# A change to a kernel

A Trainium2 kernel in raw Bass. Each change is traced through the code before it is run; then its result is given, and at the end why.

## The inputs

From the reference program:

~~~python
kernel_name = 'mk_sandwich_d1_jaxref_r4_043234'
_drawn_inputs = setup_inputs
def setup_inputs(seed: int=0):
    np.random.seed(seed)
    _w = jnp.asarray
    def _L0_attn_setup():
        import jax, jax.numpy as jnp
        import numpy as np
        D_MODEL = 256
        N_HEADS = 32
        HEAD_DIM = D_MODEL // N_HEADS
        EPS = 1e-05
        key = jax.random.key(seed)
        ks = jax.random.split(key, 6)
        B, S = (2, 512)
        scale = 1.0 / np.sqrt(D_MODEL)
        return {'x': jax.random.normal(ks[0], (B, S, D_MODEL), dtype=jnp.float32), 'Wqkv_w': jax.random.normal(ks[1], (3 * D_MODEL, D_MODEL), dtype=jnp.float32) * scale, 'Wqkv_b': jax.random.normal(ks[2], (3 * D_MODEL,), dtype=jnp.float32) * 0.01, 'gn_w': jnp.ones((D_MODEL,), dtype=jnp.float32), 'gn_b': jnp.zeros((D_MODEL,), dtype=jnp.float32), 'out_w': jax.random.normal(ks[3], (D_MODEL, D_MODEL), dtype=jnp.float32) * scale, 'out_b': jax.random.normal(ks[4], (D_MODEL,), dtype=jnp.float32) * 0.01}
    _L0_attn_in = _L0_attn_setup()
    def _L0_ffn_setup():
        import jax, jax.numpy as jnp
        import numpy as np
        TOP_K = 2
        def _ffn(x, gw, uw, dw):
            return jax.nn.silu(x @ gw.T) * (x @ uw.T) @ dw.T
        key = jax.random.key(seed)
        ks = jax.random.split(key, 8)
        w = lambda k, shape: jax.random.normal(k, shape, jnp.float32) * 0.02
        return dict(x=jax.random.normal(ks[0], (4, 512, 256), jnp.float32), gate_w=w(ks[1], (8, 256)), expert_gate=w(ks[2], (8, 704, 256)), expert_up=w(ks[3], (8, 704, 256)), expert_down=w(ks[4], (8, 256, 704)), shared_gate=w(ks[5], (704, 256)), shared_up=w(ks[6], (704, 256)), shared_down=w(ks[7], (256, 704)))
    _L0_ffn_in = _L0_ffn_setup()
    _d = {'L0_attn_x': _L0_attn_in['x'], 'L0_attn_Wqkv_w': _L0_attn_in['Wqkv_w'], 'L0_attn_Wqkv_b': _L0_attn_in['Wqkv_b'], 'L0_attn_gn_w': _L0_attn_in['gn_w'], 'L0_attn_gn_b': _L0_attn_in['gn_b'], 'L0_attn_out_w': _L0_attn_in['out_w'], 'L0_attn_out_b': _L0_attn_in['out_b'], 'L0_ffn_gate_w': _L0_ffn_in['gate_w'], 'L0_ffn_expert_gate': _L0_ffn_in['expert_gate'], 'L0_ffn_expert_up': _L0_ffn_in['expert_up'], 'L0_ffn_expert_down': _L0_ffn_in['expert_down'], 'L0_ffn_shared_gate': _L0_ffn_in['shared_gate'], 'L0_ffn_shared_up': _L0_ffn_in['shared_up'], 'L0_ffn_shared_down': _L0_ffn_in['shared_down']}
    _x0 = _d['L0_attn_x']
    _d['L0_attn_x'] = jax.random.normal(jax.random.fold_in(jax.random.key(seed), 1), (8, 512, 256), dtype=_x0.dtype)
    del _x0
    return _d
def setup_inputs(seed=0):
    import zlib
    import numpy as np
    out = dict(_drawn_inputs(seed))
    spreads = {'L0_attn_gn_w': (1.0, 0.2), 'L0_attn_gn_b': (0.0, 0.1)}
    factors = {}
    for name, (base, spread) in spreads.items():
        noise = np.random.default_rng([zlib.crc32(name.encode()), seed]).standard_normal(out[name].shape)
        drawn = base * np.exp(spread * noise) if base else spread * noise
        out[name] = jnp.asarray(drawn.astype(out[name].dtype))
    for name, factor in factors.items():
        out[name] = (out[name] * factor).astype(out[name].dtype)
    return out
~~~

## The kernel

This version passes the check below. Parts that the changes do not touch are left out, as marked.

~~~python
from contextlib import ExitStack
import concourse.bass as bass
from concourse import mybir
F32 = mybir.dt.float32
F16 = mybir.dt.float16
I32 = mybir.dt.int32
BF16 = mybir.dt.bfloat16
ALU = mybir.AluOpType
ACT = mybir.ActivationFunctionType
AX = mybir.AxisListType
P = 128
B, S, D = 8, 512, 256
HD = 8
TOK = B * S
NT = S // P
KD = D // P
E = 8
F = 704
FC = 6
GU = 2 * F
GJ = GU // P
TW = 256
TT = TW // P
NTILE = 2 * TOK // TW + E - 1
NCOL = NTILE * TT
NTB = TOK // P
EPS = 1e-5
X_SCALE = 2.0 ** 11
SLOT_GU = 2 * KD * GU
SLOT_DN = FC * 2 * D
NSLOT = E + 1
NPRE = 7
ORDER = [("ctx",), ("G", 0), ("ctx_out",), ("G", 1), ("channel_stats",), ("H", 0), ("group_mean",), ("G", 2), ("H", 1), ("D", 0),
         ("G", 3), ("ln1_stats",), ("H", 2), ("group_var",), ("H", 3), ("ln1_apply",), ("G", 4), ("ctx_norm",), ("D", 1), ("G", 5),
         ("D", 2), ("turn1",), ("out",), ("H", 4), ("turn1_out",), ("G", 6), ("q",), ("G", 7), ("prep_max", 0), ("H", 5), ("lno_stats",),
         ("H", 6), ("lno_apply",), ("D", 3), ("q_out",), ("G", 8), ("x2",), ("H", 7), ("D", 4), ("D", 5), ("kv", 0), ("H", 8),
         ("kv_out", 0), ("ln2_apply",), ("prep_max", 1), ("prep_max", 2), ("G", 9), ("kv", 1), ("rows2",), ("G", 10), ("H", 9),
         ("kv_out", 1), ("kv", 2), ("prep_diag",), ("kv_out", 2), ("H", 10), ("kv", 3), ("prep_spread",), ("kv_out", 3), ("prep_scale",),
         ("D", 6), ("G", 11), ("state",), ("H", 11), ("D", 7), ("state_out",), ("prep", 0), ("D", 8), ("prep", 1), ("prep", 2), ("D", 9),
         ("D", 10), ("prep", 3), ("D", 11), ("logits",), ("logits_out",)]
START = [(-1, "busy", 12), (-1, "ln1_stats"), (-1, "busy", 4), (-1, "ln1_apply"), (-1, "turn1"), (-1, "busy", 14), (-1, "turn1_out"), (-1, "q"), (-1, "q_out"), (-1, "kv", 0),
         (-1, "kv_out", 0), (0, "prep_max", 0), (-1, "kv", 1), (0, "prep_max", 1), (-1, "kv_out", 1), (-1, "kv", 2), (0, "prep_max", 2),
         (-1, "kv_out", 2), (-1, "kv", 3), (0, "prep_diag"), (-1, "kv_out", 3), (-1, "state"), (-1, "state_out"), (0, "ctx"),
         (0, "ctx_out"), (0, "prep_spread"), (0, "channel_stats"), (0, "busy", 9), (0, "ln1_stats"), (0, "group_mean"), (0, "busy", 9), (0, "group_var"),
         (0, "busy", 8), (0, "ln1_apply"), (0, "turn1"), (0, "ctx_norm"), (0, "prep_scale"), (0, "turn1_out"), (0, "prep", 0), (0, "prep", 1), (0, "out"),
         (0, "lno_stats"), (0, "q"), (0, "prep", 2), (0, "lno_apply"), (0, "q_out"), (0, "busy", 10), (0, "kv", 0), (0, "kv_out", 0), (0, "kv", 1),
         (0, "kv_out", 1), (0, "kv", 2), (0, "kv_out", 2), (0, "x2"), (0, "ln2_apply"), (0, "kv", 3), (0, "turn2"), (0, "kv_out", 3),
         (0, "state"), (0, "xhl"), (0, "state_out"), (0, "rows2"), (0, "logits"), (0, "prep", 3), (0, "logits_out")]
PE_FIRST, PE_SECOND = tuple(range(B)), (0, B - 1)
def turned_before(b, by_pe):
    n = sum(c < b for c in by_pe)
    return n, b - n
FIRST_HALF = ("ln1_stats", "ln1_apply", "turn1", "turn1_out", "q", "q_out", "kv", "kv_out", "state", "state_out")
PART_B = ((0, B - 1), (B - 1, B))
PART = tuple((NT * lo, NT * hi) for lo, hi in PART_B)
LAST_ORDER = [("ctx",), ("G", 0), ("ctx_out",), ("G", 1), ("channel_stats",), ("H", 0), ("group_mean",), ("H", 1), ("G", 2), ("group_var",),
# ... lines 57 to 76 stand in the diff
DONE = [min(GROUP * b + 11, NTILE) for b in range(B)]
CTX, GMEAN, GVAR, OUT, TURN1, QU, TURN2, STATE, LOGIT = 0, 2, 3, 4, 6, 8, 14, 16, 17
KV_USES = [10, 11, 12, 13]
BANK = {CTX: 0, CTX + 1: 1, GMEAN: 2, GVAR: 3, OUT: 0, OUT + 1: 1, TURN1: 2, TURN1 + 1: 3, QU: 2, QU + 1: 3,
        10: 0, 11: 1, 12: 2, 13: 3, TURN2: 0, TURN2 + 1: 1, STATE: 2, LOGIT: 3}
USES_FIRST = [TURN1, TURN1 + 1, QU, QU + 1] + KV_USES + [STATE]
USES_SECOND = [CTX, CTX + 1, GMEAN, GVAR, OUT, OUT + 1, TURN2, TURN2 + 1, LOGIT]
TERMS = [(k, hw, hx) for k in range(KD) for hw, hx in ((0, 0), (0, 1), (1, 0))]
USES = {"ctx": (CTX, CTX + 1), "group_mean": (GMEAN,), "group_var": (GVAR,), "out": (OUT, OUT + 1), "turn1": (TURN1, TURN1 + 1), "q": (QU, QU + 1),
        "turn2": (TURN2, TURN2 + 1), "state": (STATE,), "logits": (LOGIT,)}
PROGRAM = [(step[0], step[1:]) for step in START]
PROGRAM += [(b, step) for b in range(1, B - 1) for step in ORDER if b < NPRE or not step[0].startswith("prep")]
PROGRAM += [(B - 1, step) for step in LAST_ORDER]
BANK_USES = [(b, n) for b, step in PROGRAM if not (step[0] == "turn1" and b + 1 not in PE_FIRST or step[0] == "turn2" and b not in PE_SECOND) for n in ((KV_USES[step[1]],) if step[0] == "kv" else USES.get(step[0], ()))]
def build(nc, x_in, gu_in, dn_in, wqkv_in, wout_in, cols_in, out):
    xf = x_in.rearrange("b s d -> (b s) d")
    of = out.rearrange("b s d -> (b s) d")
    with ExitStack() as ctx:
        def sb(name, cols, dt=F32, parts=P):
            return ctx.enter_context(nc.sbuf_tensor(name, [parts, cols], dt))
        def sem(name):
            return ctx.enter_context(nc.semaphore(name))
        xn2_d = nc.dram_tensor("xn2_d", (TOK, D + E), F32, kind="Internal").ap()
        x2_d = nc.dram_tensor("x2_d", (TOK, D), F32, kind="Internal").ap()
        acc_d = nc.dram_tensor("acc_d", (TOK + TT * P, D), F32, kind="Internal").ap()
        wgu = sb("wgu", NSLOT * SLOT_GU, F16)
        wdn = sb("wdn", NSLOT * SLOT_DN, F16)
        att = sb("att", 5120)
        xres = att[:, 0:1024].rearrange("p (t d) -> p t d", t=NT)
        xn = att[:, 1024:2048].rearrange("p (t d) -> p t d", t=NT)
        kv = att[:, 1024:3072].rearrange("p (t c) -> p t c", t=NT)
        orow = att[:, 2048:3072].rearrange("p (t d) -> p t d", t=NT)
        xq = att[:, 3072:4096].bitcast(F16).rearrange("p (h k s) -> p h k s", h=2, k=KD)
        qT = att[:, 4096:5120].rearrange("p (k s) -> p k s", k=KD)
        xhl = sb("xhl", 2 * KD * S, F16)
        spare = wgu[:, (E - 1) * SLOT_GU:E * SLOT_GU]
        xhl_v = [a.rearrange("p (h k s) -> p h k s", h=2, k=KD) for a in (xhl[:, :], spare[:, 0:2 * KD * S])]
        rows1 = wdn[:, (E - 1) * SLOT_DN:(E - 1) * SLOT_DN + 2 * NT * D].rearrange("p (t h d) -> p t h d", t=NT, h=2)
        rows2 = spare[:, 2 * KD * S:2 * KD * S + 2 * NT * D].rearrange("p (t h d) -> p t h d", t=NT, h=2)
        attw = sb("attw", 2816)
        wqkvT = attw[:, 0:1536].bitcast(F16).rearrange("p (h k c) -> p h k c", h=2, k=KD)
        woT = attw[:, 1536:2048].rearrange("p (k c) -> p k c", k=KD)
        NB = 6
        nmr2 = attw[:, 2524:2528]
        bias_blocks = attw[:, 2048:2432].bitcast(BF16)
        bias3 = attw[:, 2496:2514]
        bias_rest = attw[:, 2514:2520]
        bias16 = attw[:, 2520:2523].bitcast(BF16)
        pick_f = wgu[:, 2 * SLOT_GU:].bitcast(F32)[:, 0:NB * P].rearrange("p (n m) -> p n m", n=NB)
        silu = sb("silu", 2 * TW)
        hf = sb("hf", 2 * TW)
        hT = sb("hT", (FC * 2 - 1) * TW, F16)
        ysb = sb("ysb", TT * D)
        ident = sb("ident", P)
        mask = sb("mask", P)
        upper = sb("upper", P)
        ones = sb("ones", P)
        iota16 = sb("iota16", P, F16)
        ones16 = sb("ones16", P, BF16)
# ... lines 136 to 139 left out
        logits = sb("logits", NTB * E)
# ... lines 141 to 158 left out
        idx = sb("idx", NCOL, I32)
# ... lines 160 to 162 left out
        eid = sb("eid", NTILE, I32)
# ... lines 164 to 173 left out
        idx_s = attw[:, 2688:2688 + NCOL].bitcast(I32)
# ... lines 175 to 179 left out
        STATIC = E * TT
        REST = NCOL - STATIC
# ... lines 182 to 185 left out
        col16 = state[:, NTB:NTB + NTILE].bitcast(F16)
# ... lines 187 to 190 left out
        picked = upper[:, 0:NCOL]
# ... lines 192 to 194 left out
        xg = attw[:, 0:2 * TT * (D + E)].rearrange("p (r t d) -> p r t d", r=2, t=TT)
        xt16 = xhl[:, :].rearrange("p (r h k s) -> p r h k s", r=2, h=2, k=KD)
        y_mid, x2_mid, x2_end, y_end = (att[:, 1024 * n:1024 * (n + 1)].rearrange("p (t d) -> p t d", t=NT) for n in range(4))
        ps = [ctx.enter_context(nc.psum_tensor(f"ps{i}", [P, 512], F32)) for i in range(8)]
        gu_ps, y_ps, att_ps, max_ps = ps[0:2], ps[2:4], ps[3:7], ps[7]
# ... lines 200 to 274 left out
        eid_made = sem("eid_made")
# ... lines 276 to 293 left out
        order_made = sem("order_made")
        order_spread = sem("order_spread")
# ... lines 296 to 307 left out
        def wait(eng, s, value):
            if not (isinstance(value, int) and value <= 0):
# ... lines 310 to 335 left out
        def passed(eng):
            eng.sem_inc(wait_passed, 1)
# ... lines 338 to 343 left out
        def inverted(n):
            return (att_ps[1][:, 0:STATIC], att_ps[3][:, 2 * P:2 * P + REST])[n]
        def y_bank(u, tt):
            return y_ps[u][:, tt * D:(tt + 1) * D]
        def att_bank(n):
            return att_ps[BANK[n]]
# ... lines 350 to 367 left out
        def _(sp):
# ... lines 369 to 386 left out
            def turn2(b):
# ... lines 388 to 390 left out
                for t in range(NT):
                    sp.dma_start_transpose(xhl_v[b % 2].rearrange("p h k s -> p (h k) s")[:, :, t * P:(t + 1) * P],
                                           rows2[:, t].rearrange("p h d -> p (h d)")).then_inc(x2_turned, 16)
            def batch(b):
# ... lines 395 to 403 left out
                if not isinstance(b, int) or b > 0:
# ... lines 405 to 407 left out
                else:
                    turn2(b)
                sp.dma_start(xn2_d[bass.ds(b * S, S), 0:D].rearrange("(t p) d -> p t d", p=P),
                             rows2.rearrange("p t h d -> p t (h d)").bitcast(F32)).then_inc(xn2_stored, 16)
                if not isinstance(b, int) or b < B - 1:
                    if not isinstance(b, int) or b < B - 2:
# ... lines 414 to 417 left out
                if not isinstance(b, int) or b > 0:
                    store_shared(2 * b - 1)
            def store_shared(t):
                sp.wait_ge(y_made, (t + 3) * TT)
                sp.dma_start(acc_d[bass.ds(t * TW, TW), :].rearrange("(t p) d -> p t d", p=P),
                             ysb[:, :].rearrange("p (t d) -> p t d", t=TT)).then_inc(y_stored, 16)
            load_stage(0, stg_gu, stg_dn)
            sp.dma_start(acc_d[TOK:TOK + TT * P, :], xf[0:TT * P, :]).then_inc(spare_rows, 16)
# ... lines 426 to 445 left out
            def turn_x(i):
# ... lines 447 to 449 left out
                for t in range(TT):
                    sp.dma_start_transpose(xt16[:, r].rearrange("p h k s -> p (h k) s")[:, :, t * P:(t + 1) * P],
                                           xg[:, r, t, 0:D].bitcast(F16)).then_inc(xt_turned[r], 16)
            def load_mid(b):
# ... lines 454 to 456 left out
                sp.wait_ge(scattered, 16 * TT * DONE[b])
# ... lines 458 to 461 left out
            for i in range(NTILE):
# ... lines 463 to 477 left out
            sp.wait_ge(scattered, 16 * TT * NTILE)
# ... lines 479 to 486 left out
        def _(pool):
            g = nc.gpsimd
            g.memset(ident[:, :], 0.0).then_inc(link_p, 1)
            g.memset(ones[:, :], 1.0).then_inc(link_p, 1)
# ... lines 491 to 547 left out
            def gather_x(i, r, first):
# ... lines 549 to 552 left out
                g.tensor_copy(idxc[:, 2 * r:2 * r + 2], idx[:, bass.ds(i * TT, TT)]).then_inc(idxc_made, 1)
                pool.wait_ge(idxc_made, i + 1)
                passed(pool)
                for t in range(TT):
                    g.indirect_dma_start(xg[:, r, t, :], None, xn2_d[:, :],
                                         bass.IndirectOffsetOnAxis(ap=idxc[:, 2 * r + t:2 * r + t + 1], axis=0)).then_inc(xg_loaded[r], 16)
            def scatter(i):
                pool.wait_ge(y_made, (2 * B + i + 3) * TT)
                wait(pool, scattered, 16 * TT * i)
                g.tensor_copy(idxc[:, 4:6], idx_s[:, bass.ds(i * TT, TT)]).then_inc(idxs_made, 1)
                pool.wait_ge(idxs_made, i + 1)
                passed(pool)
                for t in range(TT):
# ... lines 566 to 587 left out
            for i in range(NTILE - 3, NTILE):
                scatter(i)
                if i == NTILE - 3:
# ... lines 591 to 595 left out
        def _(act):
            a = nc.scalar
            act.sem_inc(y_made, 2 * TT)
            act.sem_inc(y_stored, 16)
# ... lines 600 to 625 left out
            def y_out(t, u, slot, routed=None):
# ... lines 627 to 629 left out
                else:
                    wait(act, scattered, 16 * TT * routed)
                    act.wait_ge(yw_made, routed + 1)
                passed(act)
                for tt in range(TT):
                    by = scale_of(slot, 2) if routed is None else yw[:, TT * u + tt:TT * u + tt + 1]
                    ins = a.activation(ysb[:, tt * D:(tt + 1) * D], y_bank(u, tt), ACT.Copy, scale=by)
                    ins.then_inc(y_made, 1)
            def ffn_step(kind, n, t0, slot):
                t, c = t0 + n // FC, n % FC
                if kind == "H":
# ... lines 641 to 653 left out
            def route_probs(n):
                act.wait_ge(diff_made, n + 1)
                a.activation(part_of(r_p, n), part_of(r_t, n), ACT.Exp).then_inc(exp_made, 1)
            for b, step in PROGRAM:
# ... lines 658 to 660 left out
                if kind == "route_probs":
                    route_probs(step[1])
# ... lines 663 to 694 left out
                if kind == "xhl" and b in PE_SECOND:
# ... lines 696 to 699 left out
                if kind == "rows2":
# ... lines 701 to 703 left out
                    a.activation(rows2[:, :, 0, :], xres, ACT.Copy, scale=X_SCALE).then_inc(rows2_hi, 1)
# ... lines 705 to 710 left out
                if kind == "logits_out":
                    use_done(act, b, LOGIT)
                    a.activation(logits[:, bass.ds(b * NT * E, NT * E)], att_bank(LOGIT)[:, 0:NT * E], ACT.Copy, scale=colv[:, 15:16]).then_inc(logits_made, 1)
            for step in TAIL:
                if step[0] in "GDH":
                    ffn_step(step[0], step[1], 2 * B - 2, 0)
            def lay_out(i, c):
                kind, s, n = LATE.get((i, c), ("", 0, 0)) if isinstance(i, int) else ("", 0, 0)
# ... lines 719 to 729 left out
            def routed(i, r, slot, before, b=None, n=0, out_at=3):
# ... lines 731 to 735 left out
                for c in range(1, FC):
# ... lines 737 to 739 left out
                    if c == out_at and before is not None:
                        if isinstance(i, int) and i == 1:
# ... lines 742 to 744 left out
            def expert_of(i):
                if isinstance(i, int) and i == E:
                    act.wait_ge(eid_made, 1)
                return act.value_load(eid[0:1, bass.ds(i, 1)], min_val=1, max_val=E)
# ... lines 749 to 756 left out
            for i in range(NTILE - 3, NTILE):
                s1 = expert_of(i)
                routed(i, i % 2, s1, True, b=B - 2, n=i - NTILE + 3, out_at=2 if i == NTILE - 1 else 3)
            hidden_hi(2 * B + NTILE - 1, 5)
            y_out(2 * B + NTILE - 1, 0, None, NTILE - 1)
# ... lines 762 to 768 left out
        def _(pe):
            te = nc.tensor
            pe.sem_inc(dn_done, FC)
            pe.wait_ge(const_made, 7)
            spreads, ranks_taken = [0], [0]
            def gate_up(t, c, slot, x, x_sem, x_count):
# ... lines 775 to 779 left out
                for j, at in halves:
                    o = gu_ps[c % 2][:, at:at + TW]
                    for n, (k, hw, hx) in enumerate(TERMS):
                        ins = te.matmul(o, slot_gu(slot, hw, k, j), x(hx, k), start=(n == 0), stop=(n == len(TERMS) - 1))
                ins.then_inc(gu_done, 1)
            def down(t, u, c, slot, tiles_out=2):
                q = t * FC + c
                if c == 0:
                    pe.wait_ge(y_made, (t + tiles_out) * TT)
                pe.wait_ge(lo_made, q + 3)
                for tt in range(TT):
# ... lines 791 to 794 left out
                    for n, (hh, hw) in enumerate(pairs):
                        ins = te.matmul(y_bank(u, tt), h(hh), slot_dn(slot, c, hw), start=(c == 0 and n == 0 and tt == 0),
                                        stop=(c == FC - 1 and n == 1 and tt == TT - 1))
                ins.then_inc(dn_done, 1)
            def ffn_step(kind, n, t0, b):
                t, c = t0 + n // FC, n % FC
                if kind == "G":
# ... lines 802 to 807 left out
            def spread(s):
# ... lines 809 to 812 left out
                te.matmul(max_ps[:, 0:2 * P], ones16[:, :], diag[:, :], start=True, stop=True).then_inc(max_spread, 1)
            def each(a, n):
                return a.rearrange("p (o e) -> p o e", o=1).to_broadcast([P, n, E])
            def ranks(n):
# ... lines 817 to 821 left out
                te.matmul(dst, upper16, m16[:, E * t0:E * t1], start=True, stop=False)
                for b in range(PART_B[n][0]):
                    te.matmul(dst.rearrange("p (t e) -> p t e", e=E), ones16[:, :], each(bsum16[:, E * b:E * b + E], t1 - t0), start=False, stop=False)
                for t in range(t0, t1 - 1):
                    ins = te.matmul(dst[:, E * (t + 1 - t0):].rearrange("p (t e) -> p t e", e=E), ones16[:, :], each(m16[:, E * t:E * t + E], t1 - 1 - t),
# ... lines 827 to 829 left out
            def invert(n, g):
# ... lines 831 to 835 left out
                for h in range(OHB):
                    for m in range(2):
                        hi = oh_first[:, m, OHB * g + h, :] if n == 0 else oh_rest[g % 2][:, m, h, :]
                        ins = te.matmul(inverted(n), oh_lo[g][:, m, h, :], hi, start=(g == 0 and h == 0 and m == 0), stop=(g == OHG - 1 and h == OHB - 1 and m == 1))
                ins.then_inc(rest_used if n else first_used, 1)
            def turn(b, n, rows, made, count):
                pe.wait_ge(made, count)
                for k in range(KD):
                    bank_ready(pe, b, n + k)
                    for t in range(NT):
                        ins = te.transpose(att_bank(n + k)[:, t * P:(t + 1) * P], rows[:, t, k * P:(k + 1) * P], ident[:, :])
                    ins.then_inc(att_done, 1)
            def keep_busy(n):
                cols = ones16[:, :].rearrange("p (o m) -> p o m", o=1).to_broadcast([P, 4, P])
                for _ in range(n):
                    te.matmul(gu_ps[1][:, :].rearrange("p (o m) -> p o m", o=4), ones16[:, :], cols, start=True, stop=True)
            for b, step in PROGRAM:
# ... lines 853 to 861 left out
                if kind == "kv" and b < 0 and step[1] == 0:
                    pe.wait_ge(bias_split, 1)
                    te.transpose(max_ps[0:3 * NB, 2 * P:3 * P], bias3, ident[:, :]).then_inc(bias_turned, 1)
# ... lines 865 to 867 left out
                if kind == "q":
                    x1_ready(pe, b + 1)
                    if isinstance(b, int) and b < 0:
                        pe.wait_ge(w_lo_made, 1)
                        pe.wait_ge(setup_loaded, 16)
                    for m in range(KD):
                        bank_ready(pe, b, QU + m)
                        for n, (k, hw, hx) in enumerate(TERMS):
                            ins = te.matmul(att_bank(QU + m)[:, :], wqkvT[:, hw, k, m * P:(m + 1) * P], xq[:, hx, k, :], start=(n == 0), stop=(n == len(TERMS) - 1))
                        ins.then_inc(att_done, 1)
                if kind == "kv":
                    t = step[1]
                    bank_ready(pe, b, KV_USES[t])
                    for n, (k, hw, hx) in enumerate(TERMS):
                        te.matmul(att_bank(KV_USES[t])[:, :], xq[:, hx, k, t * P:(t + 1) * P], wqkvT[:, hw, k, D:3 * D], start=(n == 0), stop=False)
                    if b < 0 and t == 0:
                        pe.wait_ge(bias_made, 1)
                    te.matmul(att_bank(KV_USES[t])[:, :], ones16[:, :], bias_blocks[:, 0:4 * P], start=False, stop=True).then_inc(att_done, 1)
                if kind == "state":
                    pe.wait_ge(kv_made, NT * (b + 2))
                    bank_ready(pe, b, STATE)
                    for m in range(KD):
                        for t in range(NT):
                            ins = te.matmul(att_bank(STATE)[:, m * P:(m + 1) * P], kv[:, t, m * P:(m + 1) * P],
                                            kv[:, t, D + m * P:D + (m + 1) * P], start=(t == 0), stop=(t == NT - 1))
                    ins.then_inc(att_done, 1)
                if kind == "ctx":
                    pe.wait_ge(state_made, b + 1)
                    pe.wait_ge(q_made, KD * (b + 1))
                    for m in range(KD):
                        bank_ready(pe, b, CTX + m)
                        te.matmul(att_bank(CTX + m)[:, :], state[:, m * P:(m + 1) * P], qT[:, m, :], start=True, stop=True).then_inc(att_done, 1)
                if kind == "group_mean":
                    pe.wait_ge(gstat_made, 2 * b + 1)
                    bank_ready(pe, b, GMEAN)
                    te.matmul(att_bank(GMEAN)[:, 0:4], mask[:, :], gst[:, 0:4], start=True, stop=True).then_inc(att_done, 1)
                if kind == "group_var":
                    pe.wait_ge(gstat_made, 2 * b + 2)
                    bank_ready(pe, b, GVAR)
                    te.matmul(att_bank(GVAR)[:, 0:2], mask[:, :], gst[:, 8:10], start=True, stop=True).then_inc(att_done, 1)
                if kind == "out":
                    pe.wait_ge(ctxn_made, KD * (b + 1))
                    for h in range(2):
                        bank_ready(pe, b, OUT + h)
                        for t in (2 * h, 2 * h + 1):
                            for k in range(KD):
                                te.matmul(att_bank(OUT + h)[:, (t % 2) * D:(t % 2 + 1) * D], qT[:, k, t * P:(t + 1) * P], woT[:, k, :],
                                          start=(k == 0), stop=False)
                            ins = te.matmul(att_bank(OUT + h)[:, (t % 2) * D:(t % 2 + 1) * D], ones16[:, :], bias_blocks[:, 4 * P:6 * P], start=False, stop=True)
                        ins.then_inc(att_done, 1)
                if kind == "route_slots":
                    ranks(step[1])
                if kind == "turn2" and b in PE_SECOND:
                    turn(b, TURN2, xres, xn2_made, b + 1)
                if kind == "logits":
                    x2_ready(pe, b)
                    if b == 0:
                        pe.wait_ge(gate_made, 2)
                    bank_ready(pe, b, LOGIT)
                    for t in range(NT):
                        for n, (k, hw, hx) in enumerate(TERMS):
                            g = (hw * KD + k) * E
                            ins = te.matmul(att_bank(LOGIT)[:, t * E:(t + 1) * E], xhl_v[b % 2][:, hx, k, t * P:(t + 1) * P], gate16[:, g:g + E],
                                            start=(n == 0), stop=(n == len(TERMS) - 1))
                    ins.then_inc(att_done, 1)
            for step in TAIL:
                kind = step[0]
                if kind in "GDH":
                    ffn_step(kind, step[1], 2 * B - 2, B)
                if kind == "route_slots":
                    ranks(step[1])
                if kind == "route_counts":
                    pe.wait_ge(logits_made, B)
                    for b in range(B):
# ... lines 942 to 950 stand in the diff
                t = 2 * B + i
                def gu(c):
                    kind, s, n = LATE.get((i, c), ("", 0, 0)) if isinstance(i, int) else ("", 0, 0)
                    if c == 0 and isinstance(i, int) and i < E:
                        pe.wait_ge(prep_lo, NG * (max(i + 1, NPRE - 1) + 1))
# ... lines 956 to 961 stand in the diff
                if before is not None:
                    down(t - 1, 1 - r, 3, before)
                gu(1)
                if before is not None:
                    down(t - 1, 1 - r, 4, before)
                gu(2)
                if before is not None:
                    down(t - 1, 1 - r, 5, before)
                after = later() if later else None
                gu(3)
                down(t, r, 0, slot, 2 if isinstance(i, int) and i == 0 else 1)
                gu(4)
                down(t, r, 1, slot)
                gu(5)
                down(t, r, 2, slot)
                return after
            def expert_of(i):
                if isinstance(i, int) and i == E:
                    pe.wait_ge(eid_made, 1)
                return pe.value_load(eid[0:1, bass.ds(i, 1)], min_val=1, max_val=E)
            slot_before, slot_next = pe.alloc_register("slot_before"), pe.alloc_register("slot_next")
            for i in range(E - 1):
                routed(i, i % 2, i + 1, i if i else None)
            s0, s1 = E, routed(E - 1, 1, E, E - 1, later=lambda: expert_of(E))
            for i in range(E, E + GROUP):
                s0, s1 = s1, routed(i, i % 2, s1, s0, later=lambda: expert_of(i + 1))
            pe.reg_mov(slot_before, s0)
            pe.reg_mov(slot_next, s1)
            with pe.Fori(E + GROUP, NTILE - 2 - GROUP, GROUP) as i:
                s0 = pe.snap(slot_before, min_val=1, max_val=E)
                s1 = pe.snap(slot_next, min_val=1, max_val=E)
                for j in range(GROUP):
                    s0, s1 = s1, routed(i + j, j % 2, s1, s0, later=lambda: expert_of(i + j + 1))
                pe.reg_mov(slot_before, s0)
                pe.reg_mov(slot_next, s1)
            s0 = pe.snap(slot_before, min_val=1, max_val=E)
            s1 = pe.snap(slot_next, min_val=1, max_val=E)
            for i in range(NTILE - 3, NTILE):
                last = i == NTILE - 1
                s0, s1 = s1, routed(i, i % 2, s1, s0, later=None if last else lambda: expert_of(i + 1))
            for c in (3, 4, 5):
                down(2 * B + NTILE - 1, 0, c, s0)
        @block.vector
        def _(dve):
            v = nc.vector
            dve.sem_inc(h_made, 2)
            dve.sem_inc(lo_made, 2)
            def weight_max():
                dve.wait_ge(wqkv_staged, 16)
                v.tensor_reduce(mx[:, 0:1], early, AX.XY, ALU.max, apply_absolute_value=True).then_inc(setup_link, 1)
                dve.wait_ge(gate_loaded, 16)
                v.tensor_reduce(mx[:, 1:2], gateT, AX.X, ALU.max, apply_absolute_value=True).then_inc(setup_link, 1)
                dve.wait_ge(const_made, 7)
                dve.wait_ge(setup_link, 2)
                v.tensor_scalar(diag[:, 0:P], ident[:, :], mx[:, 0:1], None, ALU.mult)
                v.tensor_scalar(diag[:, P:2 * P], ident[:, :], mx[:, 1:2], None, ALU.mult).then_inc(diag_made, 1)
            def weight_scale():
                dve.wait_ge(max_spread, 1)
# ... lines 1020 to 1100 left out
            def ffn_step(kind, n, t0, slot):
                if kind == "H":
# ... lines 1103 to 1139 left out
            def rl(ins):
                ins.then_inc(rt_link, 1)
                rlinks[0] += 1
                dve.wait_ge(rt_link, rlinks[0])
# ... lines 1144 to 1148 left out
            def route(kind, n):
                t0, t1 = PART[n]
                count = t1 - t0
                lg, pr, df, o1, o2, mm, cc, xx = (part_of(arr, n) for arr in (logits[:, :], r_p, r_t, r_o1, r_o2, m16[:, :], r_c, r_x))
# ... lines 1153 to 1161 left out
                if kind == "route_probs":
# ... lines 1163 to 1165 left out
                if kind == "route_norm":
# ... lines 1167 to 1170 left out
                if kind == "route_top1":
                    first_of(o1, m1)
                if kind == "route_top2":
# ... lines 1174 to 1179 left out
                if kind == "route_weights":
# ... lines 1181 to 1190 left out
                if kind == "route_positions":
                    if n == 0:
                        v.tensor_scalar(tokf[:, 0:NTB // 2], tokf[:, 0:NTB // 2], -float(TOK // 2), None, ALU.add)
# ... lines 1194 to 1211 left out
            def one_hi(dst, lo, hi, c0, c1, made):
                shape = [P, 2, hi - lo, c1 - c0]
                h4 = hif16.rearrange("p (m j o) -> p m j o", m=2, o=1)[:, :, lo:hi, :].to_broadcast(shape)
                c4 = col16[:, c0:c1].rearrange("p (a b c) -> p a b c", a=1, b=1).to_broadcast(shape)
# ... lines 1216 to 1218 left out
            def one_lo(g):
# ... lines 1220 to 1223 left out
            def route_indices(n):
# ... lines 1225 to 1228 left out
                lo, hi = ((0, STATIC), (STATIC, NCOL))[n]
                nums, empty, late = (attw[:, 2064 + NCOL * m + lo:2064 + NCOL * m + hi] for m in range(3))
# ... lines 1231 to 1233 left out
                if n == 0:
                    v.tensor_scalar(small[:, 0:1], tokf[:, 0:1], float(TOK), None, ALU.add)
                    v.tensor_scalar(small[:, 1:2], tokf[:, 0:1], float(TOK + P), None, ALU.add)
                rl(v.scalar_tensor_tensor(out=nums, in0=nums, scalar=float(TOK // 2), in1=late, op0=ALU.add, op1=ALU.add))
                v.scalar_tensor_tensor(out=idx[:, lo:hi], in0=empty, scalar=-float(TOK // 2), in1=nums, op0=ALU.mult, op1=ALU.add).then_inc(idx_made, 1)
                late3, empty3 = (arr.rearrange("p (i h) -> p i h", h=TT) for arr in (late, empty))
                for h in range(TT):
# ... lines 1241 to 1244 left out
            for b, step in PROGRAM:
# ... lines 1246 to 1328 left out
                    v.tensor_tensor(att[:, 0:1024], att[:, 0:1024], att[:, 2048:3072], ALU.add).then_inc(x2_made, 1)
                    dve.wait_ge(x2_made, b + 1)
                    stats(lambda t: xres[:, t, :], b, LN2)
                if kind == "ln2_apply":
                    dve.wait_ge(rstd_made[LN2], b + 1)
                    v.scalar_tensor_tensor(out=nmr2[:, :], in0=mv[LN2].rearrange("p (t s) -> p t s", s=2)[:, :, 0], scalar=-1.0,
                                           in1=rstd[LN2][:, :], op0=ALU.mult, op1=ALU.mult).then_inc(nmr2_made, 1)
                if kind == "xhl" and b in PE_SECOND:
                    for k in range(KD):
                        dve.wait_ge(hi_x_made, KD * turned_before(b, PE_SECOND)[0] + k + 1)
                        v.scalar_tensor_tensor(out=xhl_v[b % 2][:, 1, k, :], in0=att_bank(TURN2 + k)[:, :], scalar=X_SCALE, in1=xhl_v[b % 2][:, 0, k, :],
                                               op0=ALU.mult, op1=ALU.subtract).then_inc(xhl_made, 1)
                if kind == "rows2":
                    dve.wait_ge(rows2_hi, b + 1)
                    v.scalar_tensor_tensor(out=rows2[:, :, 1, :], in0=xres, scalar=X_SCALE, in1=rows2[:, :, 0, :], op0=ALU.mult, op1=ALU.subtract).then_inc(rows2_made, 1)
            for step in TAIL:
                kind = step[0]
                if kind in "GDH":
                    ffn_step(kind, step[1], 2 * B - 2, 0)
                if kind in ("route_norm", "route_top1", "route_top2", "route_weights", "route_positions"):
                    route(kind, step[1])
                if kind == "one_lo":
                    if step[1] == 0:
                        dve.wait_ge(rows2_hi, B)
                        dve.wait_ge(x2_stored, 16 * B)
                    one_lo(step[1])
                if kind == "one_hi":
                    if step[1] == 0:
                        c3 = col16.rearrange("p (i h) -> p i h", h=TT)
                        for h in range(TT):
                            ins = v.tensor_scalar(c3[:, 0:E, h], expert_at, 1.0 / P, float(h), ALU.mult, ALU.add)
                        rl(ins)
                    one_hi(oh_first[:, :, PART[step[1]][0]:PART[step[1]][1], :], PART[step[1]][0], PART[step[1]][1], 0, STATIC, first_hi_made)
                if kind == "route_indices":
                    route_indices(0)
                if kind == "route_segments":
                    dve.wait_ge(counted, 1)
                    rl(v.tensor_scalar(seg_i, att_ps[3][:, 0:B * E], float(TW - 1), float(TW), ALU.add, ALU.max))
                    rl(v.tensor_scalar(seg_i, seg_i, 8, None, ALU.logical_shift_right))
                    rl(v.tensor_copy(seg_n, seg_i))
                    v.tensor_scalar(row_i[:, 1:2], row_i[:, 0:1], float(P), None, ALU.add)
                    rl(v.tensor_scalar(expert_tile, expert_at, 1.0 / TW, -float(P), ALU.mult, ALU.add))
                if kind == "route_order":
                    b8 = expert_tile.rearrange("p (o e) -> p o e", o=1).to_broadcast([P, B, E])
                    v.tensor_scalar(seg_l[:, 0:E], seg_n[:, 0:E], -1.0, None, ALU.add)
                    v.tensor_copy(seg_ve[:, 64:128].rearrange("p (b e) -> p b e", e=E), rev[:, :].rearrange("p (o e) -> p o e", o=1).to_broadcast([P, B, E]))
                    rl(v.tensor_tensor(seg_l[:, E:64], seg_n[:, E:64], seg_n[:, 0:56], ALU.subtract))
                    rl(v.tensor_tensor_scan(seg_z, ones[:, 0:64], seg_l, 0.0, ALU.mult, ALU.add))
                    v.tensor_scalar(order[:, 0:1], row_i[:, 0:1], -float(E), None, ALU.add)
                    rl(v.scalar_tensor_tensor(out=seg_v, in0=seg_n, scalar=-float(E), in1=seg_z, op0=ALU.add, op1=ALU.subtract))
                    rl(v.tensor_tensor(te8(seg_v), te8(seg_v), b8, ALU.add))
                    rl(v.tensor_scalar(seg_oh, seg_z, order[:, 0:1], None, ALU.is_le))
                    rl(v.tensor_reduce(order[:, 1:2], seg_oh, AX.X, ALU.add))
                    rl(v.tensor_scalar(seg_oh, iota16[:, 0:64], order[:, 1:2], None, ALU.is_equal))
                    s2 = seg_ve.rearrange("p (a n) -> p a n", a=2)
                    rl(v.tensor_tensor(s2, s2, seg_oh.rearrange("p (o n) -> p o n", o=1).to_broadcast([P, 2, 64]), ALU.mult))
                    rl(v.tensor_reduce(order[:, 2:4], s2, AX.X, ALU.add))
                    v.tensor_tensor(order[:, 4:5], order[:, 2:3], row_i[:, 1:2], ALU.add)
# ... lines 1387 to 1399 stand in the diff
                late_links[0] += 1
                dve.wait_ge(late_link, late_links[0])
            def lay_out(i, c):
                kind, s, n = LATE.get((i, c), ("", 0, 0)) if isinstance(i, int) else ("", 0, 0)
                stage = (stg_gu, stg_dn) if s < E else (last_gu, last_dn)
                if kind == "max":
                    prep_max(s, n, *stage)
                if kind == "diag":
                    prep_diag(s)
                if kind == "scale":
# ... lines 1410 to 1415 stand in the diff
                if kind == "indices":
                    route_indices(1)
            def ml(ins, b, n):
                ins.then_inc(mid_link, 1)
                dve.wait_ge(mid_link, 2 * b + n)
                passed(dve)
            def row_stats(rows, at, lo, hi):
                for t in range(lo, hi):
                    ins = v.bn_stats(st6[at][:, 6 * t:6 * t + 6], rows[:, t, :])
                return ins
            def row_means(at, n):
                for t in range(n):
                    ins = v.bn_aggr(mv[at][:, 2 * t:2 * t + 2], st6[at][:, 6 * t:6 * t + 6])
                return ins
            def row_var(at, n):
                v.tensor_scalar(ve[at][:, 0:n], mv[at].rearrange("p (t s) -> p t s", s=2)[:, 0:n, 1], EPS, None, ALU.add).then_inc(cmb_ve, 1)
            def row_shift(at, n):
                v.scalar_tensor_tensor(out=cmb_shift[at][:, 0:n], in0=mv[at].rearrange("p (t s) -> p t s", s=2)[:, 0:n, 0], scalar=-1.0,
                                       in1=rstd[at][:, 0:n], op0=ALU.mult, op1=ALU.mult).then_inc(cmb_nmr, 1)
            def mid(b, n, c):
                if b is None:
                    return
                if (n, c) == (1, 1):
                    dve.wait_ge(acc_loaded, 16 * (b + 1))
                    passed(dve)
                    row_stats(y_mid, 0, 0, 2)
                if (n, c) == (1, 2):
                    ml(row_stats(y_mid, 0, 2, 4), b, 1)
                if (n, c) == (1, 3):
                    ml(row_means(0, NT), b, 2)
                    row_var(0, NT)
                if (n, c) == (2, 1):
                    dve.wait_ge(cmb_rstd, b + 1)
                    passed(dve)
                    row_shift(0, NT)
                if n == 3 and c in (1, 3):
                    if c == 1:
                        dve.wait_ge(cmb_norm, b + 1)
                        passed(dve)
                        dve.wait_ge(x2_loaded, 16 * (b + 1))
                        passed(dve)
                    at = slice(c - 1, c + 1)
                    ins = v.tensor_tensor(x2_mid[:, at], x2_mid[:, at], y_mid[:, at], ALU.add)
                    if c == 3:
                        ins.then_inc(out_made, 1)
            def routed(i, r, slot, before, b=None, n=0):
                t = 2 * B + i
                gate_up(t, 0, slot)
                dve.wait_ge(y_made, (t + 1) * TT)
                passed(dve)
                v.tensor_scalar(yw[:, TT * r:TT * (r + 1)], xg[:, r, :, bass.ds(slot + (D - 1), 1)].rearrange("p t o -> p (t o)"), scale_of(slot, 2), None,
                                ALU.mult).then_inc(yw_made, 1)
                if before:
                    hidden_lo(t - 1, 5)
                lay_out(i, 0)
                for c in range(1, FC):
                    gate_up(t, c, slot)
                    hidden_lo(t, c - 1)
                    lay_out(i, c)
                    mid(b, n, c)
            def expert_of(i):
                return dve.value_load(eid[0:1, bass.ds(i, 1)], min_val=1, max_val=E)
# ... lines 1478 to 1484 left out
            for i in range(NTILE - 3, NTILE):
                s1 = expert_of(i)
                routed(i, i % 2, s1, True, b=B - 2, n=i - NTILE + 3)
            hidden_lo(2 * B + NTILE - 1, 5)
# ... lines 1489 to 1550 left out
~~~

## The check

Each version is built for the chip and then run in the instruction-level simulator with its race detector on. The run must end, and the outputs must be finite and agree with the reference within bounds. A version can fail by a data race, a semaphore race, a deadlock, NaN or inf, wrong values, a read of memory that it has not written, or a refusal by the build. The simulator fills memory that was never written with NaN and refuses most reads of bytes that still belong to an earlier tile.

## Change 1, to the kernel above

~~~diff
--- before.py
+++ after.py
@@ -57,20 +57,20 @@
          ("G", 3), ("H", 2), ("G", 4), ("ctx_norm",), ("H", 3), ("H", 4), ("out",), ("route_probs", 0), ("G", 5), ("lno_stats",),
          ("D", 0), ("G", 6), ("H", 5), ("G", 7), ("D", 1), ("D", 2), ("lno_apply",), ("G", 8), ("route_norm", 0), ("route_top1", 0), ("D", 3), ("H", 6),
          ("x2",), ("H", 7), ("D", 4), ("H", 8), ("D", 5), ("ln2_apply",), ("route_top2", 0), ("H", 9), ("D", 6), ("G", 9), ("D", 7),
-         ("turn2",), ("G", 10), ("xhl",), ("H", 10), ("rows2",), ("G", 11), ("D", 8), ("logits",), ("route_weights", 0), ("D", 9), ("logits_out",), ("D", 10),
-         ("H", 11), ("route_probs", 1), ("route_slots", 0), ("D", 11)]
-TAIL = [("G", 0), ("route_positions", 0), ("H", 0), ("route_norm", 1), ("G", 1), ("route_top1", 1), ("G", 2), ("H", 1), ("D", 0), ("route_top2", 1),
-        ("one_lo", 0), ("G", 3), ("H", 2), ("route_slots", 1), ("D", 1), ("route_weights", 1), ("one_lo", 1), ("one_hi", 0), ("G", 4), ("H", 3),
-        ("D", 2), ("invert", 0), ("route_positions", 1), ("one_lo", 2), ("one_lo", 3), ("invert", 1), ("G", 5), ("H", 4), ("D", 3), ("invert", 2),
-        ("one_lo", 4), ("one_lo", 5), ("invert", 3), ("invert", 4), ("G", 6), ("one_lo", 6), ("one_lo", 7), ("one_hi", 1), ("invert", 5),
-        ("invert", 6), ("invert", 7), ("route_indices", 0), ("H", 5), ("D", 4), ("route_counts",), ("G", 7), ("H", 6), ("D", 5),
-        ("route_segments",), ("G", 8), ("H", 7), ("D", 6), ("route_order",), ("G", 9), ("H", 8), ("D", 7), ("G", 10), ("H", 9), ("D", 8),
-        ("route_table",), ("G", 11), ("H", 10), ("D", 9), ("H", 11), ("D", 10), ("D", 11)]
-PREP_AT = ((0, 2, 4, 6, 7, 8, 9, 11, 13, 15), (26, 27, 28, 29, 30, 31, 32, 34, 35, 37))
+         ("turn2",), ("G", 10), ("xhl",), ("H", 10), ("rows2",), ("G", 11), ("D", 8), ("logits",), ("route_weights", 0), ("route_slots", 0), ("D", 9), ("logits_out",),
+         ("D", 10), ("route_probs", 1), ("route_positions", 0), ("H", 11), ("D", 11)]
+TAIL = [("G", 0), ("one_lo", 0), ("route_norm", 1), ("G", 1), ("H", 0), ("route_top1", 1), ("G", 2), ("H", 1), ("D", 0), ("route_top2", 1), ("G", 3),
+        ("H", 2), ("D", 1), ("route_slots", 1), ("one_lo", 1), ("route_weights", 1), ("G", 4), ("H", 3), ("D", 2), ("route_positions", 1), ("one_hi", 0),
+        ("G", 5), ("H", 4), ("D", 3), ("one_lo", 2), ("one_lo", 3), ("invert", 0), ("invert", 1), ("G", 6), ("H", 5), ("D", 4), ("one_lo", 4), ("one_lo", 5),
+        ("G", 7), ("H", 6), ("D", 5), ("invert", 2), ("invert", 3), ("one_lo", 6), ("one_lo", 7), ("one_hi", 1), ("G", 8), ("H", 7), ("D", 6),
+        ("invert", 4), ("invert", 5), ("invert", 6), ("invert", 7), ("route_indices", 0), ("G", 9), ("H", 8), ("D", 7), ("route_counts",), ("G", 10),
+        ("H", 9), ("D", 8), ("G", 11), ("H", 10), ("D", 9), ("H", 11), ("D", 10), ("D", 11), ("route_segments",), ("route_order",)]
+PREP_AT = ((1, 2, 4, 6, 7, 20, 22, 24, 26, 28), (27, 29, 30, 31, 32, 33, 34, 35, 37, 38))
 PREP_STEPS = (("max", 0), ("max", 1), ("max", 2), ("diag", 0), ("spread", 0), ("scale", 0), ("prep", 0), ("prep", 1), ("prep", 2), ("prep", 3))
 LATE = {divmod(at, FC): (step[0], s, step[1]) for s in range(NPRE, NSLOT) for at, step in zip(PREP_AT[s - NPRE], PREP_STEPS)}
-HOT_AT = (1, 3, 5, 10, 12, 14, 16, 18)
+HOT_AT = (3, 5, 8, 10, 12, 14, 16, 18)
 LATE |= {divmod(at, FC): ("one_hi", 0, g) for g, at in enumerate(HOT_AT)}
+LATE |= {(0, 2): ("table", 0, 0)}
 LATE |= {divmod(HOT_AT[-1] + 3, FC): ("indices", 0, 0)}
 INVERT_AT = {divmod(at + 2, FC): g for g, at in enumerate(HOT_AT)}
 GROUP = 4
@@ -942,9 +942,6 @@
                         ins = te.matmul(att_ps[3][:, E * b:B * E].rearrange("p (t e) -> p t e", e=E), ones16[:, :], each(bsum16[:, E * b:E * b + E], B - b),
                                         start=(b == 0), stop=(b == B - 1))
                     ins.then_inc(counted, 1)
-                if kind == "route_order":
-                    pe.wait_ge(order_made, 1)
-                    te.matmul(att_ps[2][:, 0:NCOL], ones[:, :], picked, start=True, stop=True).then_inc(order_spread, 1)
                 if kind == "invert":
                     invert(0, step[1])
             def routed(i, r, slot, before, later=None):
@@ -956,6 +953,9 @@
                     gate_up(t, c, slot, lambda h, k: xt16[:, r, h, k, :], xt_turned[r], 16 * (i + 2 - r))
                     if kind == "spread":
                         spread(s)
+                    if isinstance(i, int) and (i, c) == (0, 0):
+                        pe.wait_ge(order_made, 1)
+                        te.matmul(att_ps[2][:, 0:NCOL], ones[:, :], picked, start=True, stop=True).then_inc(order_spread, 1)
                     if isinstance(i, int) and (i, c) in INVERT_AT:
                         invert(1, INVERT_AT[i, c])
                 gu(0)
@@ -1387,13 +1387,13 @@
                     rl(v.tensor_scalar(order[:, 5:6], order[:, 3:4], -1.0, float(E), ALU.mult, ALU.add))
                     v.tensor_scalar(picked[:, 0:NTILE], ident[:, 0:NTILE], order[:, 4:5], None, ALU.mult)
                     v.tensor_scalar(picked[:, NTILE:NCOL], ident[:, 0:NTILE], order[:, 5:6], None, ALU.mult).then_inc(order_made, 1)
-                if kind == "route_table":
-                    dve.wait_ge(order_spread, 1)
-                    c3 = col16.rearrange("p (i h) -> p i h", h=TT)
-                    for h in range(TT):
-                        v.tensor_scalar(c3[:, E:, h], att_ps[2][:, E:NTILE], float(TT), float(h), ALU.mult, ALU.add)
-                    rl(v.tensor_scalar(eid[:, :], att_ps[2][:, NTILE:NCOL], 1.0, float(E), ALU.add, ALU.min))
-                    dve.sem_inc(eid_made, 1)
+            def route_table():
+                dve.wait_ge(order_spread, 1)
+                c3 = col16.rearrange("p (i h) -> p i h", h=TT)
+                for h in range(TT):
+                    v.tensor_scalar(c3[:, E:, h], att_ps[2][:, E:NTILE], float(TT), float(h), ALU.mult, ALU.add)
+                rl(v.tensor_scalar(eid[:, :], att_ps[2][:, NTILE:NCOL], 1.0, float(E), ALU.add, ALU.min))
+                dve.sem_inc(eid_made, 1)
             late_links = [0]
             def ll(ins):
                 ins.then_inc(late_link, 1)
@@ -1410,6 +1410,8 @@
                     prep_scale(s, ll)
                 if kind == "prep":
                     prep(s, n, *stage)
+                if kind == "table":
+                    route_table()
                 if kind == "one_hi":
                     wait(dve, rest_used, n - 1)
                     one_hi(oh_rest[n % 2], OHB * n, OHB * (n + 1), STATIC, NCOL, rest_hi_made)
~~~

### Trace

1. The hunks, in order.
 - LAST_ORDER: `("route_slots", 0)` moves ahead of `("logits_out",)`, and `("route_positions", 0)` comes in from TAIL.
 - TAIL: `one_lo` 0 comes second; the inverts come later; `route_table` is gone; `route_segments` and `route_order` come last.
 - PREP_AT: both rows are new. HOT_AT: its first entries change from 1, 3, 5 to 3, 5, 8.
 - LATE: a new entry `{(0, 2): ("table", 0, 0)}`.
 - PE TAIL: the `route_order` matmul (wait `order_made`, write `att_ps[2]`, increment `order_spread`) is removed.
 - PE `gu`: the same wait and matmul at (i, c) = (0, 0).
 - Vector: `route_table` becomes a function. `lay_out`: a new branch on `"table"`.

2. LAST_ORDER and TAIL by producers. `route_top2` 0 still comes before `route_slots` 0 and `route_positions` 0 after it, so m16 for part 0 comes before the ranks, and the ranks before their reader. Which bank `ranks(0)` writes is in the lines left out (817 to 821), so whether it meets bank 3 (`LOGIT: 3`), still unread by `logits_out`, cannot be decided here. In TAIL, `one_hi` 0 comes before `invert` 0, each `one_lo` g before `invert` g, and `one_hi` 1 before `invert` 7. With OHB token tiles per group and the part boundary at 28 of 32, the last part belongs to the last group, provided OHB is 4. `route_indices` 0 follows `invert` 7. The list order holds.

3. `one_lo` 0 now stands before the first H of TAIL, and vector waits `dve.wait_ge(x2_stored, 16 * B)` there. Could that store depend on something vector does later? The issue place of the x2 store is in the left-out SP lines; `store_shared(2 * b - 1)` comes at the end of `batch` and would need y_made. This cannot be closed or confirmed from the printed lines.

4. Removal of the PE block in TAIL and its waits. The old pair was: vector increments `order_made`, PE waits it, PE increments `order_spread`, vector waits it in `route_table`. Now vector does `route_order` as the last TAIL step. PE enters `routed(0, ...)`, runs `gu(0)`: `gate_up(16, 0, ...)`, then `pe.wait_ge(order_made, 1)`.
 Is there a cycle? Vector needs, up to `route_order`, only `counted` and the FFN results of TAIL, all of which PE issued earlier. Vector then does `gate_up` 0 of tile 0, lay_out(0,0), c = 1, c = 2 and waits `order_spread` inside lay_out(0, 2). PE gives that after gu(0). No cycle.

5. Operands of the moved matmul: `ones[:, :]` and `picked`, which is `upper[:, 0:NCOL]`, an SBUF view written by the two tensor_scalars before `order_made`. NTILE is 2*4096/256 + 7 = 39, NCOL is 78, so 78 fp32 columns in one bank of `att_ps[2]`. Legal for TensorE. The second increment carries both writes only in so far as vector completes in order, and the PSUM output has its reader behind `order_spread`.

6. Who reads the table's results? `col16` columns from STATIC = 16 on are read by `one_hi` of kind (n), the first now at HOT_AT[0] = 3, that is (0, 3), after (0, 2) on the same engine and after the `rl` wait. `eid` is read from tile E = 8 on: PE has `pe.wait_ge(eid_made, 1)` at i == E, ScalarE the same. `dve.sem_inc(eid_made, 1)` comes after the `rl` wait, so the data has landed. Those reads are ordered.

7. Now the dictionary LATE itself, entry by entry. FC is 6, s = 7 takes PREP_AT[0] = (1, 2, 4, 6, 7, 20, 22, 24, 26, 28) with PREP_STEPS:
 - 1 → (0,1) max 0
 - 2 → (0,2) max 1
 - 4 → (0,4) max 2
 - 6 → (1,0) diag
 - 7 → (1,1) spread
 - 20 → (3,2) scale
 - 22, 24, 26, 28 → prep 0 to 3.
 s = 8: 27, 29, 30, 31, 32, 33, 34, 35, 37, 38. HOT_AT: 3, 5, 8, 10, 12, 14, 16, 18. Indices: 18 + 3 = 21.
 Do keys collide? HOT and 21 meet none of the PREP numbers. The table's key, however, is (0, 2), and divmod(2, 6) is (0, 2).

8. What does that collision do? `LATE |= {(0, 2): ("table", 0, 0)}` is a dict update: the right side replaces the value. The entry `("max", 7, 1)` is lost. In `lay_out(0, 2)` vector now finds kind "table" and runs `route_table()`; no other entry names ("max", 7, 1), and PROGRAM only carries prep steps for `b < NPRE`, slots 0 to 6. So `prep_max(7, 1)` is never issued. Before the change the number 2 was also max 1 of slot 7, with nothing written over it.

9. What follows? Vector runs max 0 at (0,1), table at (0,2), max 2 at (0,4), then at (1,0) `prep_diag(7)`. The diag step multiplies the identity by columns of `mx`, as `weight_max` shows for the weights, where the reads of `mx` stand behind `dve.wait_ge(setup_link, 2)`, one count per reduce. The Trainium skill says that a same-engine read after write on VectorE needs a semaphore or an intervening op, so prep_diag must wait on a count of the maxima.
 `prep_max(s, n, *stage)` and `prep_diag(s)` get no link function (unlike `prep_scale(s, ll)`), which points to a fixed semaphore and a value made from s. Their bodies are in the left-out lines 1103 to 1139. If each max counts one and the wait is three per slot, slot 7 reaches 3*7 + 2 = 23 against 24.

10. Would anything later supply the missing count? The next max is slot 8's at 27, (4, 3), behind (1, 0) on the same engine's stream. Vector would stand at prep_diag(7) for ever. PE then waits at gu(1) of tile 1 for `spread(7)`, and for lo_made of tile 1; ScalarE and the gathers follow.

11. The alternative, if the count is a Python-side tally instead: the second maximum would be stale from slot 6, drawn from weights of the same spread, and the scale nearly right. That would end as finite values, perhaps close enough. Less likely, given the signatures.

12. Weighing. The certain fact is that slot 7 never has its second maximum taken, because the table's key overwrites it. The first consequence met is `prep_diag(7)` in tile 1 waiting for a count that does not come. The unseen places in steps 2 and 3 are only possible faults, and step 3 would also end in a hang. The forecast is a deadlock.

Verdict before the run: it deadlocks (chance of passing: 8 in 100).

### Result

The version deadlocked.

~~~text
DeadlockException: Deadlock detected!
simulate(): machine quiescent with 6 timeline(s) still parked — deadlock:
  Core 0: DVE waits for an instruction of its own.
  The program has branches, so an instruction said to be still to come may never run.
  Core 0: DVE is stuck at I-14291 (EventSemaphore, just before kernel.py:1118): mx_made (Sem158) is 23 and must be >= 24. DVE I-14470 (TensorReduce, kernel.py:1114) would add 1, but comes 106 instructions after this wait, on the same engine; 2 more instructions would add to it.
  Core 0: PL is stuck at I-568 (TensorCopy, kernel.py:562): y_made (Sem172) is 36 and must be >= 38. ACT I-2218 (Activation, kernel.py:636) would add 1, but comes 10 instructions after I-2203, where ACT is stuck; 37 more instructions would add to it.
  Core 0: ACT is stuck at I-2203 (EventSemaphore, just before kernel.py:610): gu_done (Sem166) is 104 and must be >= 105. PE I-6534 (Matmult, kernel.py:783) would add 1, but comes 28 instructions after I-6503, where PE is stuck; 105 more instructions would add to it.
  Core 0: PE is stuck at I-6503 (EventSemaphore, just before kernel.py:813): diag_made (Sem160) is 8 and must be >= 9. DVE I-14295 (TensorScalarPtr, kernel.py:1121) would add 1, but comes 3 instructions after I-14291, where DVE is stuck; 1 more instruction would add to it.
  Core 0: SP is stuck at I-225 (DmaTransposeAnt, kernel.py:451): gu_done (Sem166) is 104 and must be >= 108. PE I-6534 (Matmult, kernel.py:783) would add 1, but comes 28 instructions after I-6503, where PE is stuck; 105 more instructions would add to it.
~~~

## Trying a fix

Steps 7 to 9 found it: key (0, 2) of the table overwrites max 1 of slot 7, so `mx_made` stays at 23 below 24, and the others park behind DVE. The table needs a free key before (0, 3); only (0, 0) is left.

~~~diff
--- before.py
+++ after.py
@@ -71,5 +71,5 @@
 HOT_AT = (3, 5, 8, 10, 12, 14, 16, 18)
 LATE |= {divmod(at, FC): ("one_hi", 0, g) for g, at in enumerate(HOT_AT)}
-LATE |= {(0, 2): ("table", 0, 0)}
+LATE |= {(0, 0): ("table", 0, 0)}
 LATE |= {divmod(HOT_AT[-1] + 3, FC): ("indices", 0, 0)}
 INVERT_AT = {divmod(at + 2, FC): g for g, at in enumerate(HOT_AT)}
~~~

Number 0 is in neither PREP_AT row, HOT_AT nor the indices key, so all three maxima of slot 7 are issued and the count reaches 24. Vector waits for `order_spread` after its first `gate_up`; PE sends it at the end of `gu(0)`, needing only the earlier `order_made`, so no cycle forms. The table still precedes the first late `one_hi`. The risk is a fault beyond tile 1 from the new places of the preparation, which the deadlock hid. Chance of passing: 85 in 100.

The patched version passed the check.

The run confirms that a key of its own for the table ends the deadlock; it used the simulator, not a chip. The patch cures the fault: all three maxima of slot 7 are issued. It gives up two chunks of room between PE's matmul and vector's wait. Starting the first row of `PREP_AT` with 0, 1 would also free (0, 2). "needing only the earlier `order_made`" is false of `gu(0)`, which first waits on `prep_lo`.

## Why change 1 failed

The deciding rule comes from the code: a dict update replaces the value of a key that is already there, without an error. The passing kernel also had max 1 at number 2, but no table entry: the table stood in `TAIL`, so nothing could overwrite it. No chip run was made, but no increment could meet that wait, so it would hang as well; the Trainium skill names an unsatisfiable semaphore wait as a cause of hangs.

The trace in hindsight. Steps 7 and 8 decided it; step 9's count is the message's own.

Step 10 is false in "and for lo_made of tile 1": PE is parked only on `diag_made`, inside `gu(1)`, and never reaches that wait.

Step 9's "must wait" does not follow from the rule it cites, which also accepts an intervening op. Its fixed semaphore was a guess from signatures, and the result confirms it, closing step 11's alternative. Steps 2 and 3 rested on left-out lines. The patched version differs from the failing one only in the table's key, so `ranks(0)` and the `x2_stored` wait stand there and pass the simulator. Step 2 made OHB of 4 a condition: its definition is not printed, but eight groups over the 32 token tiles give 4. Step 4's "only" is false: vector's `TAIL` also waits on `rows2_hi`, which ScalarE increments, and on `x2_stored`. Its finding of no cycle stands, since vector passed (0, 2) in the first run and stopped at (1, 0).

To carry over. When a change adds an entry to a schedule dict with an update, compute every key of the existing entries and check that none equals the new one; a replaced entry silently drops its step and the semaphore count that goes with it.
